# A change to a kernel

A Trainium2 kernel in raw Bass. Each change is traced through the code before it is run; then its result is given, and at the end why.

## The inputs

From the reference program:

~~~python
kernel_name = 'mk_conv_attn_hybrid_d4_conv_nhwc768_r4_4a4d87'
~~~

The reference program's inputs, by name, type and shape:

~~~text
x: float32 [4, 16, 16, 192]
L0_conv_ln1_w: float32 [192]
L0_conv_ln1_b: float32 [192]
L0_conv_qkv_w: float32 [192, 576]
L0_conv_qkv_b: float32 [576]
L0_conv_proj_w: float32 [192, 192]
L0_conv_proj_b: float32 [192]
L0_conv_rel_pos_h: float32 [27, 16]
L0_conv_rel_pos_w: float32 [27, 16]
L0_conv_ln2_w: float32 [192]
L0_conv_ln2_b: float32 [192]
L0_conv_fc1_w: float32 [192, 768]
L0_conv_fc1_b: float32 [768]
L0_conv_fc2_w: float32 [768, 192]
L0_conv_fc2_b: float32 [192]
L1_conv_w_qkv: float32 [192, 576]
L1_conv_b_qkv: float32 [576]
L1_conv_rel_pos_h: float32 [63, 16]
L1_conv_rel_pos_w: float32 [63, 16]
L1_conv_w_proj: float32 [192, 192]
L1_conv_b_proj: float32 [192]
L2_attn_wq: float32 [192, 192]
L2_attn_bq: float32 [192]
L2_attn_wk: float32 [192, 192]
L2_attn_bk: float32 [192]
L2_attn_wv: float32 [192, 192]
L2_attn_bv: float32 [192]
L2_attn_wo: float32 [192, 192]
L2_attn_bo: float32 [192]
L2_ffn_norm1_w: float32 [192]
L2_ffn_w_qkv: float32 [192, 288]
L2_ffn_w_out: float32 [192, 192]
L2_ffn_norm2_w: float32 [192]
L2_ffn_w_router: float32 [192, 16]
L2_ffn_w_gate_up: float32 [16, 192, 768]
L2_ffn_w_down: float32 [16, 384, 192]
L3_attn_w_q: float32 [192, 192]
L3_attn_w_k: float32 [192, 192]
L3_attn_w_v: float32 [192, 192]
L3_attn_w_o: float32 [192, 192]
L3_attn_w_ln1: float32 [192]
L3_attn_w_ln2: float32 [192]
L3_attn_w_ffn_w1: float32 [768, 192]
L3_attn_w_ffn_w2: float32 [192, 768]
L3_attn_w_ffn_w3: float32 [768, 192]
L3_ffn_Wg_s: float32 [1, 192, 384]
L3_ffn_Wu_s: float32 [1, 192, 384]
L3_ffn_Wd_s: float32 [1, 384, 192]
L3_ffn_Wg_r: float32 [8, 192, 384]
L3_ffn_Wu_r: float32 [8, 192, 384]
L3_ffn_Wd_r: float32 [8, 384, 192]
L3_ffn_W_router: float32 [192, 8]
L3_ffn_expert_bias: float32 [8]
~~~

## The kernel

This version passes the check below. Parts that the changes do not touch are left out, as marked.

~~~python
from contextlib import ExitStack, contextmanager
import concourse.bass as bass
from concourse import mybir
F32 = mybir.dt.float32
BF16 = mybir.dt.bfloat16
I32 = mybir.dt.int32
U32 = mybir.dt.uint32
ALU = mybir.AluOpType
ACT = mybir.ActivationFunctionType
AX = mybir.AxisListType
IMAGES, SIDE, C = 4, 16, 192
TOKENS = SIDE * SIDE
P = 128
TILES = IMAGES * TOKENS // P
PAIR = 2
PT = PAIR * TOKENS // P
PN = PAIR * TOKENS
HEADS, HD = 12, 16
CH = C // 2
VW = HD + 1
WS = 14
WN = WS * WS
WINDOWS = 4
QSCALE = HD ** -0.5
# ... lines 25 to 29 left out
SORTED_TILES = {E: PICKS + E - 1 for E in (16, 8)}
SLOT_TILES = SORTED_TILES[16]
assert SLOT_TILES == SORTED_TILES[8] + TILES
WINDOW_BOX = [(0, 14, 0, 14), (0, 14, 14, 2), (14, 2, 0, 14), (14, 2, 14, 2)]
WINDOW_AT = [0, 196, 224, 252]
class Chain:
    def __init__(self, eng, sem):
        self.eng, self.sem, self.n = eng, sem, 0
    def free(self, ins):
        self.n += 1
        ins.then_inc(self.sem, 1)
    def wait(self):
        self.eng.wait_ge(self.sem, self.n)
# ... lines 43 to 49 left out
def stage(nc, names):
    sems = []
    def sem(name):
        sems.append(nc.alloc_semaphore(name=unique(names, name)))
        return sems[-1]
# ... lines 55 to 69 left out
    for _ in range(4):
# ... lines 71 to 98 left out
def dense(nc, out, lhs, rhs, n_rows=(CH, CH)):
    for k, rows in enumerate(n_rows):
        ins = nc.tensor.matmul(out, lhs(k, rows), rhs(k, rows), start=(k == 0), stop=(k == 1))
    return ins
BIASED = (CH, CH + 1)
def relative_setup(nc, env, w, windows):
    with stage(nc, env.names) as (block, sem):
# ... lines 106 to 108 left out
        def _(sp):
            for dst, src in w.loads:
                sp.dma_start(dst, src).then_inc(loaded, 16)
            sp.wait_ge(loaded, 16 * len(w.loads))
        @block.gpsimd
        def _(pool):
            chain = Chain(pool, filled)
# ... lines 116 to 121 stand in the diff
        if not windows:
            @block.tensor
            def _(pe):
                pe.wait_ge(loaded, 16 * len(w.loads))
                for n in range(2):
                    ins = nc.tensor.matmul(env.banks[0:CH, n, 0:TOKENS], w.rel[:, n, :], w.shrink[:, :],
                                           start=True, stop=True)
                ins.then_inc(win_made, 1)
        @block.vector
        def _(dve):
            chain = Chain(dve, steps)
            dve.wait_ge(loaded, 16 * len(w.loads))
# ... lines 134 to 150 left out
            chain.wait()
def relative_project(nc, env, w, ip, windows):
    R, xn, banks, ident = env.R, env.xn, env.banks, env.ident
    n_vjobs = 8 if windows else PT
    with stage(nc, env.names) as (block, sem):
        steps = sem("steps")
        normed, turned, xT_ready = sem("normed"), sem("turned"), sem("xT_ready")
# ... lines 158 to 163 stand in the diff
            chain(nc.vector.tensor_copy(R[:, :, :], env.X[:, bass.ds(ip * PT, PT), :]))
            if windows:
                normalise(nc, chain, env.s, xn, R, 1e-5, True)
            dve.sem_inc(normed, 1)
            if not windows:
# ... lines 169 to 172 left out
                chain.wait()
# ... lines 174 to 185 left out
                dve.sem_inc(affine_ready, 1)
            for g in range(6):
                dve.wait_ge(k_done, g + 1)
                src = banks[:, 4 + g % 4, :]
                if windows:
                    for n, (h0, nh, w0, nw) in enumerate(WINDOW_BOX):
                        real = src.rearrange("p (m a b) -> p m a b", m=PAIR, b=SIDE)[:, :, h0:h0 + nh, w0:w0 + nw]
                        dst = w.K[:, g, :, n * WN:(n + 1) * WN].rearrange("p m (a b) -> p m a b", b=WS)[:, :, 0:nh, 0:nw]
                        hot = w.hot[:, n * WN:(n + 1) * WN].rearrange("p (a b) -> p a b", b=WS)[:, None, 0:nh, 0:nw]
                        ins = nc.vector.tensor_tensor(dst, real, hot.to_broadcast([P, PAIR, nh, nw]), ALU.add)
                else:
                    for m in range(PAIR):
# ... lines 198 to 203 stand in the diff
            for c in range(2):
                act.wait_ge(turned, c + 1)
                if windows:
                    nc.scalar.activation(w.xT[0:CH, c, :], banks[0:CH, c, :], ACT.Identity,
                                         bias=w.nb[:, c:c + 1], scale=w.nw[:, c:c + 1]).then_inc(xT_ready, 1)
# ... lines 209 to 216 left out
            for a in range(2 + n_vjobs + 6):
                act.wait_ge(a_done, a + 1)
# ... lines 219 to 221 left out
                elif a < 2 + n_vjobs:
                    j = a - 2
                    if windows:
                        ins = nc.scalar.activation(w.V[0:98, 2 * j:2 * j + 2, :, 0:HD],
                                                   bank[0:98, 0:2 * C].rearrange("p (n h d) -> p n h d", n=2, d=HD), ACT.Copy)
# ... lines 227 to 240 stand in the diff
            @block.gpsimd
            def _(pool):
                chain = Chain(pool, xw_steps)
                pool.wait_ge(xT_ready, 2)
                for c in range(2):
                    for n, (h0, nh, w0, nw) in enumerate(WINDOW_BOX):
                        for m in range(PAIR):
                            src = w.xT[0:CH, c, m * TOKENS:(m + 1) * TOKENS].rearrange("p (a b) -> p a b", b=SIDE)
                            dst = w.xw[0:CH, c, m, n * WN:(n + 1) * WN].rearrange("p (a b) -> p a b", b=WS)
                            chain(nc.gpsimd.tensor_copy(dst[:, 0:nh, 0:nw], src[:, h0:h0 + nh, w0:w0 + nw]))
                pool.sem_inc(xw_ready, 1)
        @block.tensor
        def _(pe):
# ... lines 254 to 268 left out
            def values(j):
# ... lines 270 to 275 left out
                else:
                    for n in range(2):
                        m, at = divmod((2 * j + n) * 98, WINDOWS * WN)
                        ins = dense(nc, banks[0:98, a % 4, n * C:(n + 1) * C], lambda k, r: w.xw[0:r, k, m, at:at + 98],
                                    lambda k, r: w.wv[0:r, k, :], BIASED)
                ins.then_inc(a_done, 1)
# ... lines 282 to 287 stand in the diff
                for r in range(SIDE):
# ... lines 289 to 293 left out
                ins.then_inc(a_done, 1)
# ... lines 295 to 304 left out
class Layout:
# ... lines 306 to 313 stand in the diff
        return {"windows": WN, "full": TOKENS, "causal": (t + 1) * P}[self.kind]
    def chunk(self):
        return 98 if self.kind == "windows" else P
    def chunks(self, t):
        return self.width(t) // self.chunk()
    def parts(self, t):
# ... lines 320 to 331 stand in the diff
        h0, nh, w0, nw = WINDOW_BOX[window]
        if window == 0:
            h0, nh = 7 * t, 7
# ... lines 335 to 353 stand in the diff
        return self.w.V[:, m * 2 + c, h * self.w.kv_heads // HEADS, :]
def attend(nc, env, w, kind):
    R, banks, ident = env.R, env.banks, env.ident
    lay = Layout(kind, w)
    HP = HEADS // 2
    units = [(m, t, hp) for m in range(PAIR) for t in range(lay.tiles) for hp in range(HP)]
    U = len(units)
    ck = lay.chunk()
    with stage(nc, env.names) as (block, sem):
        scores_ready, max_ready, exp_ready = sem("scores_ready"), sem("max_ready"), sem("exp_ready")
        turned, copied, pv_done = sem("turned"), sem("copied"), sem("pv_done")
        normed, o_turned, OT_ready = sem("normed"), sem("o_turned"), sem("OT_ready")
        O_out, om_turned = sem("O_out"), sem("om_turned")
# ... lines 367 to 371 left out
        def S(u):
            return banks[:, u % 3, :].rearrange("p (h k) -> p h k", h=2)
        def PTb(u):
            return banks[:, 3 + u % 2, :].rearrange("p (s q) -> p s q", q=P)
        def O(tile):
            return banks[:, 5 + tile % 2, 0:3 * P].rearrange("p (g q) -> p g q", q=P)
        OM = banks[:, 7, 0:3 * P].rearrange("p (h d) -> p h d", d=32)
        @block.tensor
        def _(pe):
            for s in range(U + 9):
                if s < U:
# ... lines 383 to 397 stand in the diff
                    rows = lay.rows(t)
                    pe.wait_ge(exp_ready, u + 1)
                    if u >= 2:
                        pe.wait_ge(copied, u - 1)
                    for hh in range(2):
                        for c in range(lay.chunks(t)):
# ... lines 404 to 424 stand in the diff
                    rows = lay.rows(t)
                    pe.wait_ge(O_out, tile + 1)
# ... lines 427 to 452 left out
        def _(act):
            for s in range(U + 9):
# ... lines 455 to 465 left out
                tile = ends_tile(s - 4)
# ... lines 467 to 473 stand in the diff
                tile = ends_tile(s - 7)
                if tile is not None:
                    m, t, _ = units[s - 7]
                    act.wait_ge(o_turned, tile + 1)
                    for r0, rn, win in lay.parts(t):
                        for c in range(2):
                            src = banks[0:CH, 7, c * P + r0:c * P + r0 + rn]
# ... lines 481 to 486 left out
        def _(dve):
            chain = Chain(dve, steps)
            for s in range(U + 9):
                if s < U:
                    _, t, _ = units[s]
                    rows = lay.rows(t)
                    dve.wait_ge(scores_ready, s + 1)
# ... lines 494 to 498 left out
                if 0 <= u < U:
# ... lines 500 to 508 stand in the diff
                    rows = lay.rows(t)
# ... lines 510 to 513 left out
                    nc.vector.tensor_tensor(w.On[0:rows, tile % 2, :].rearrange("p (h d) -> p h d", d=HD),
                                            OM[0:rows, :, 0:HD],
                                            w.rsum[0:rows, tile % 2, :, None].to_broadcast([rows, HEADS, HD]),
                                            ALU.mult).then_inc(normed, 1)
                m = ends_image(s - 9)
                if m is not None:
                    dve.wait_ge(projected, m + 1)
                    r = R[:, 2 * m:2 * m + 2, :]
                    nc.vector.tensor_tensor(r, r, banks[:, 7, 0:2 * C].rearrange("p (t c) -> p t c", c=C),
                                            ALU.add).then_inc(added, 1)
            dve.wait_ge(added, PAIR)
# ... lines 525 to 529 left out
        chain(nc.vector.tensor_copy(x, env.R[:, :, :]))
# ... lines 531 to 542 stand in the diff
            chain(nc.vector.tensor_copy(R[:, :, :], env.X[:, bass.ds(ip * PT, PT), :]))
            normalise(nc, chain, env.s, xn, R, 1e-5, True)
            if base_ln:
                chain(nc.vector.tensor_copy(R[:, :, :], xn[:, :, :]))
# ... lines 547 to 615 stand in the diff
        @block.sync
        def _(sp):
            for dst, src in w.loads:
                sp.dma_start(dst, src).then_inc(loaded, 16)
            for dst, src in w.late_loads:
                sp.dma_start(dst, src).then_inc(w.late_loaded, 16)
            sp.wait_ge(loaded, 16 * len(w.loads))
        @block.gpsimd
        def _(pool):
            chain = Chain(pool, filled)
# ... lines 626 to 632 stand in the diff
    with stage(nc, env.names) as (block, sem):
# ... lines 634 to 637 left out
        def _(dve):
            chain = Chain(dve, steps)
            normalise(nc, chain, env.s, xn, R, 1e-5, not gated)
            dve.sem_inc(normed, 1)
# ... lines 642 to 690 left out
    R, xn, banks, ident, E = env.R, env.xn, env.banks, env.ident, w.experts
# ... lines 692 to 722 left out
        def _(pool):
            pool.wait_ge(normed, 1)
            nc.gpsimd.tensor_copy(w.M[:, bass.ds(ip * PT, PT), :], xn[:, :, :]).then_inc(kept, 1)
            pool.wait_ge(kept, 1)
        @block.scalar
        def _(act):
            for c in range(2):
                act.wait_ge(turned, c + 1)
                nc.scalar.activation(w.xT[0:CH, c, :], banks[0:CH, c, :],
                                     ACT.Identity if first else ACT.Copy,
                                     scale=w.nw2[:, c:c + 1] if first else 1.0).then_inc(xT_ready, 1)
            act.wait_ge(margin_ready, 1)
            nc.scalar.activation(w.margin[:, :], w.margin[:, :], ACT.Exp).then_inc(exp_done, 1)
        @block.tensor
        def _(pe):
            pe.wait_ge(normed, 1)
            turn_tiles(nc, banks, xn, ident, turned)
            pe.wait_ge(xT_ready, 2)
            for t in range(PT):
                ins = dense(nc, banks[:, 2, t * E:(t + 1) * E], lambda k, r: w.xT[0:r, k, t * P:(t + 1) * P],
                            lambda k, r: w.wr[0:r, k, :], w.r_rows)
            ins.then_inc(logits_done, 1)
def running_sum(nc, chain, bufs, n, at):
    src, dst = bufs
# ... lines 747 to 751 left out
        src, dst, s = dst, src, 2 * s
    return src
def sort_tokens(nc, env, w):
    banks, E = env.banks, w.experts
    with stage(nc, env.names) as (block, sem):
# ... lines 757 to 790 left out
        def _(pe):
            pe.wait_ge(picked, 1)
            hit = w.hit16[:, :, :].rearrange("p a e -> p (a e)")
            nc.tensor.matmul(banks[:, 0, 0:PICKS * E], env.above16[:, :], hit, start=True, stop=True)
            nc.tensor.matmul(banks[:, 1, 0:PICKS * E], env.ones16[:, :], hit, start=True, stop=True).then_inc(counted, 1)
        @block.gpsimd
        def _(pool):
            pool.wait_ge(env.slots_zeroed, 16)
            pool.wait_ge(slots_ready, 1)
            for a in range(PICKS):
                nc.gpsimd.indirect_dma_start(
# ... lines 802 to 807 stand in the diff
                sp.wait_ge(env.slots_zeroed, 16)
                dst = env.slots_in[SORTED_TILES[E] * P:, :].rearrange("(t p) c -> p t c", p=P)
                sp.dma_start(dst, w.M[:, :, :]).then_inc(shared_in, 16)
                sp.wait_ge(shared_in, 16)
# ... lines 812 to 826 left out
def experts(nc, env, w):
    banks, ident, E = env.banks, env.ident, w.experts
    NF = EF // P
    with stage(nc, env.names) as (block, sem):
# ... lines 831 to 842 left out
            def load(i, par, half):
                sp.wait_ge(x_turned, i + 1)
                sp.dma_start(w.xin[:, par, :], rows(env.slots_in, i)).then_inc(x_loaded[par], 16)
# ... lines 846 to 855 left out
        def _(pe):
# ... lines 857 to 891 left out
            pe.sem_inc(x_turned, 2)
# ... lines 893 to 899 stand in the diff
            def x_evacuate(i, par, half):
# ... lines 901 to 947 left out
        def _(pool):
            pool.wait_ge(y_stored[0], 16 * ((SLOT_TILES + 1) // 2))
            pool.wait_ge(y_stored[1], 16 * (SLOT_TILES // 2))
            for a in range(PICKS):
                nc.gpsimd.indirect_dma_start(
                    w.picked_y[:, a, :], None, env.slots_out[:, :],
                    bass.IndirectOffsetOnAxis(ap=w.slot_index[:, a:a + 1], axis=0)).then_inc(gathered[a // 4], 16)
class Env:
    pass
def build(nc, d, out):
    ctx = ExitStack()
    env = Env()
    env.names = {}
    def allocator(stack):
        def sb(name, shape, dt=F32):
            return stack.enter_context(nc.sbuf_tensor(unique(env.names, name), shape, dt))
        return sb
    with ctx:
        sb = allocator(ctx)
# ... lines 967 to 973 stand in the diff
        env.slots_in = nc.dram_tensor("slots_in", (SLOT_TILES * P, C), F32, kind="Internal").ap()
        env.slots_out = nc.dram_tensor("slots_out", (SLOT_TILES * P, C), F32, kind="Internal").ap()
        env.slots_zeroed = nc.alloc_semaphore(name="slots_zeroed")
        env.s = Scratch(sb)
        with stage(nc, env.names) as (block, sem):
            loaded, cast, cleared = sem("loaded"), sem("cast"), sem("cleared")
            @block.sync
            def _(sp):
                for dst, src in ((env.X[:], d["x"]), (env.ident[:], d["ident"]), (env.mask[:], d["mask"]),
                                 (env.iota[:], d["iota"])):
                    sp.dma_start(dst, src).then_inc(loaded, 16)
                sp.wait_ge(loaded, 64)
                sp.wait_ge(cleared, 3)
                sp.dma_start(env.slots_in.rearrange("(t p) c -> p t c", p=P),
                             env.zeros[:, None, :].to_broadcast([P, SLOT_TILES, C])).then_inc(env.slots_zeroed, 16)
            @block.vector
            def _(dve):
                nc.vector.memset(env.banks[:, :, :].rearrange("p a b -> p (a b)"), 0.0).then_inc(cleared, 1)
                nc.vector.memset(env.ones[:, :], 1.0).then_inc(cleared, 1)
                nc.vector.memset(env.zeros[:, :], 0.0).then_inc(cleared, 1)
# ... lines 994 to 1005 stand in the diff
        def loader(w, sb):
            w.loads = []
            def load(name, shape, key):
                t = sb(name, shape)
                w.loads.append((t[:], d[key]))
                return t
            return load
        for layer, windows in (("L0", True), ("L1", False)):
            with ExitStack() as stack:
                sb, w = allocator(stack), Env()
                attention_buffers(w, sb)
                load = loader(w, sb)
                w.wq, w.wk = load("wq", [CH + 1, 2, C], layer + "_wq"), load("wk", [CH + 1, 2, 6 * P], layer + "_wk")
                w.wv, w.wo = load("wv", [CH + 1, 2, C], layer + "_wv"), load("wo", [CH + 1, 2, C], layer + "_wo")
# ... lines 1020 to 1026 stand in the diff
                    w.win = load("win", [CH, 2, SIDE, 16], layer + "_win")
                    w.kpad = load("kpad", [P, 6], layer + "_kpad")
# ... lines 1029 to 1032 left out
                    w.K, w.V = sb("K", [P, 6, PAIR, WINDOWS * WN]), sb("V", [98, 8 * PAIR, HEADS, VW])
                    w.xw, w.hT = sb("xw", [CH + 1, 2, PAIR, WINDOWS * WN]), sb("hT", [P, FF // P, PN])
                else:
                    w.win = sb("win", [CH, 2, SIDE, 16])
                    w.rel, w.shrink = load("rel", [63, 2, CH], "L1_rel"), load("shrink", [63, TOKENS], "shrink")
                    w.gavg = load("gavg", [CH, CH], "gavg")
                    w.K, w.V = sb("K", [P, 6, PAIR, TOKENS]), sb("V", [P, PT, HEADS, VW])
# ... lines 1040 to 1051 left out
                            def _(dve):
                                store_residual(nc, Chain(dve, steps), env, ip, False)
        for layer in ("L2a", "L2f", "L3a"):
            experts_stack = ExitStack()
            x = expert_buffers(allocator(experts_stack), nc, d, layer) if layer != "L2a" else None
            with ExitStack() as stack:
                sb, w = allocator(stack), Env()
# ... lines 1059 to 1074 stand in the diff
                    w.w2 = load("w2", [P, FF // P, C], "L3a_w2")
                    w.hT, w.sg = sb("hT", [P, FF // P, PN]), sb("sg", [P, 2, PN])
# ... lines 1077 to 1090 left out
                            def _(dve):
                                store_residual(nc, Chain(dve, steps), env, ip, False)
# ... lines 1093 to 1102 left out
                        def _(pool):
                            chain = Chain(pool, filled)
                            chain(nc.gpsimd.memset(x.xT[CH:CH + 1, 1, :], 1.0))
                            chain(nc.gpsimd.memset(x.tile_expert[:, SORTED_TILES[x.experts]:], x.experts))
# ... lines 1107 to 1121 left out
            def _(sp):
                sp.dma_start(out, env.X[:]).then_inc(written, 16)
                sp.wait_ge(written, 16)
def expert_buffers(sb, nc, d, layer):
    x = Env()
    x.experts, name = (16, "L2f") if layer == "L2f" else (8, "L3f")
# ... lines 1128 to 1132 left out
    x.loads = [(x.wr[:], d[name + "_wr"])]
    x.nw2 = None
    if not x.shared:
# ... lines 1136 to 1145 stand in the diff
    x.logits, x.margin, x.g0, x.g1 = sb("logits", [P, PT, n]), sb("margin", [P, PT]), sb("g0", [P, PT]), sb("g1", [P, PT])
    x.top, x.topi = sb("top", [P, PT, 8]), sb("topi", [P, PT, 8], U32)
# ... lines 1148 to 1152 left out
    x.sum_a, x.sum_b, x.slots = (sb(name, [P, PICKS, n]) for name in ("sum_a", "sum_b", "slots"))
# ... lines 1154 to 1162 left out
def _chunked(np, w, b=None):
    a = np.zeros((CH + 1, 2, w.shape[1]), np.float32)
    a[0:CH] = w.reshape(2, CH, -1).transpose(1, 0, 2)
# ... lines 1166 to 1171 stand in the diff
    out = np.zeros(a.shape[:-1] + (6, 2, 4, HD), np.float32)
    out[..., 1, :] = a.reshape(a.shape[:-1] + (6, 2, HD))
# ... lines 1174 to 1182 left out
    at = (np.arange(n_out, dtype=np.float32) + np.float32(0.5)) * inv - np.float32(0.5)
# ... lines 1184 to 1186 left out
def _constants(np):
# ... lines 1188 to 1200 left out
    window = [(r, k) for r in range(WS) for k in range(WS)]
    c["L0_hot"] = _one_hot_rows(np, window * WINDOWS)
    c["L1_hot"] = _one_hot_rows(np, [(r, k) for r in range(SIDE) for k in range(SIDE)])
    at = np.arange(SIDE)[:, None] - np.arange(SIDE)[None, :] + SIDE - 1
    c["shrink"] = _shrink(np, 63, 2 * SIDE - 1)[:, at.reshape(-1)]
# ... lines 1206 to 1214 stand in the diff
    a["x"] = i["x"].reshape(-1, C)
    for layer, p, names in (("L0", "L0_conv_", ("qkv_w", "qkv_b", "proj_w", "proj_b")),
                            ("L1", "L1_conv_", ("w_qkv", "b_qkv", "w_proj", "b_proj"))):
        w, b, wo, bo = (i[p + n] for n in names)
# ... lines 1219 to 1224 left out
    at = row[:, None] - np.arange(WS)[None, :] + WS - 1
    win = np.zeros((6, HD, 2, SIDE, 16), np.float32)
# ... lines 1227 to 1230 left out
    for n in ("ln1_w", "ln1_b", "ln2_w", "ln2_b"):
        a["L0_" + n] = _columns(i["L0_conv_" + n])
# ... lines 1233 to 1248 stand in the diff
    a["L3a_w2"] = i["L3_attn_w_ffn_w2"].T.reshape(FF // P, P, C).transpose(1, 0, 2)
# ... lines 1250 to 1256 left out
def kernel(**inputs):
# ... lines 1258 to 1262 left out
    dram = {k: nc.dram_tensor("in_" + k, v.shape, F32, kind="ExternalInput").ap() for k, v in arrays.items()}
# ... lines 1264 to 1268 left out
~~~

## The check

Each version is built for the chip and then run in the instruction-level simulator with its race detector on. The run must end, and the outputs must be finite and agree with the reference within bounds. A version can fail by a data race, a semaphore race, a deadlock, NaN or inf, wrong values, a read of memory that it has not written, or a refusal by the build. The simulator fills memory that was never written with NaN and refuses most reads of bytes that still belong to an earlier tile.

## Change 1, to the kernel above

~~~diff
--- before.py
+++ after.py
@@ -116,6 +116,8 @@
             chain(nc.gpsimd.memset(w.V[:, :, :, HD:VW], 1.0))
             chain(nc.gpsimd.memset(w.xT[CH:CH + 1, 1, :], 1.0))
             chain(nc.gpsimd.memset(w.OT[CH:CH + 1, 1, :], 1.0))
+            chain(nc.gpsimd.memset(w.Q[64:P, 0::2, :], 0.0))
+            chain(nc.gpsimd.memset(w.Q[0:64, 1::2, :], 0.0))
             if windows:
                 chain(nc.gpsimd.memset(w.xw[0:CH, :, :, :], 0.0))
                 chain(nc.gpsimd.memset(w.xw[CH:CH + 1, 1, :, :], 1.0))
@@ -158,6 +160,17 @@
         stats_ready, group_ready, affine_ready = sem("stats_ready"), sem("group_ready"), sem("affine_ready")
         xw_ready, xw_steps = sem("xw_ready"), sem("xw_steps")
         a_done, a_out, k_done, k_out = sem("a_done"), sem("a_out"), sem("k_done"), sem("k_out")
+        odd_out = sem("odd_out")
+        def queries_out(copy, g, half):
+            rows = slice(64 * half, 64 * half + 64)
+            bank, q = banks[rows, (2 + n_vjobs + g) % 4, :], w.Q[rows, 2 * g + half, :]
+            if not windows:
+                return copy(q, bank)
+            for n, (h0, nh, w0, nw) in enumerate(WINDOW_BOX):
+                src = bank.rearrange("p (m a b) -> p m a b", m=PAIR, b=SIDE)[:, :, h0:h0 + nh, w0:w0 + nw]
+                dst = q.rearrange("p (m t) -> p m t", m=PAIR)[:, :, WINDOW_AT[n]:WINDOW_AT[n] + nh * nw]
+                ins = copy(dst.rearrange("p m (a b) -> p m a b", b=nw), src)
+            return ins
         @block.vector
         def _(dve):
             chain = Chain(dve, steps)
@@ -198,6 +211,10 @@
                         ins = nc.vector.tensor_tensor(w.K[:, g, m, :], src[:, m * TOKENS:(m + 1) * TOKENS],
                                                       w.hot[:, :], ALU.add)
                 ins.then_inc(k_out, 1)
+            for g in range(6):
+                dve.wait_ge(a_done, 2 + n_vjobs + g + 1)
+                queries_out(nc.vector.tensor_copy, g, 1).then_inc(odd_out, 1)
+            dve.wait_ge(odd_out, 6)
             dve.wait_ge(k_out, 6)
         @block.scalar
         def _(act):
@@ -227,14 +244,8 @@
                     else:
                         ins = nc.scalar.activation(w.V[:, j, :, 0:HD], bank[:, 0:C].rearrange("p (h d) -> p h d", d=HD),
                                                    ACT.Copy)
-                elif windows:
-                    for n, (h0, nh, w0, nw) in enumerate(WINDOW_BOX):
-                        src = bank.rearrange("p (m a b) -> p m a b", m=PAIR, b=SIDE)[:, :, h0:h0 + nh, w0:w0 + nw]
-                        dst = w.Q[:, a - 2 - n_vjobs, :].rearrange("p (m t) -> p m t", m=PAIR)
-                        dst = dst[:, :, WINDOW_AT[n]:WINDOW_AT[n] + nh * nw].rearrange("p m (a b) -> p m a b", b=nw)
-                        ins = nc.scalar.activation(dst, src, ACT.Copy)
                 else:
-                    ins = nc.scalar.activation(w.Q[:, a - 2 - n_vjobs, :], bank, ACT.Copy)
+                    ins = queries_out(nc.scalar.copy, a - 2 - n_vjobs, 0)
                 ins.then_inc(a_out, 1)
             act.wait_ge(a_out, 2 + n_vjobs + 6)
         if windows:
@@ -282,6 +293,8 @@
             def relative(g):
                 a = 2 + n_vjobs + g
                 pe.wait_ge(a_out, a - 3)
+                if g >= 4:
+                    pe.wait_ge(odd_out, g - 3)
                 row, c = 32 * (g % 3), g // 3
                 q = w.qT[row:row + 32, c, :].rearrange("p (m a b) -> p m a b", m=PAIR, b=SIDE)
                 o = banks[:, a % 4, :].rearrange("p (m a b) -> p m a b", m=PAIR, b=SIDE)
@@ -306,8 +319,8 @@
     def __init__(self, kind, w):
         self.kind, self.w = kind, w
         self.tiles = 3 if kind == "windows" else 2
-        self.slots = 3 if kind == "causal" else 2
-        self.slot_rows = 32 if kind == "causal" else 64
+        self.rows_in = CH if kind == "causal" else P
+        self.group = 6 if kind == "causal" else 2
     def rows(self, t):
         return P if self.kind != "windows" else (98, 98, 68)[t]
     def width(self, t):
@@ -320,12 +333,6 @@
         if self.kind != "windows":
             return [(0, P, 0)]
         return [(0, 98, 0)] if t < 2 else [(32 * (n - 1), WINDOW_BOX[n][1] * WINDOW_BOX[n][3], n) for n in (1, 2, 3)]
-    def heads(self, hp):
-        h = hp % self.slots + 2 * self.slots * (hp // self.slots)
-        return h, h + self.slots
-    def rows_of(self, h):
-        r0 = self.slot_rows * (h % self.slots)
-        return slice(r0, r0 + (HD if self.kind == "causal" else self.slot_rows)), h // self.slots
     def tokens(self, ap, m, t, window):
         if self.kind != "windows":
             return ap[:, m * TOKENS + t * P:m * TOKENS + (t + 1) * P]
@@ -335,19 +342,18 @@
         a = ap[:, m * TOKENS:(m + 1) * TOKENS].rearrange("p (a b) -> p a b", b=SIDE)
         return a[:, h0:h0 + nh, w0:w0 + nw]
     def q(self, m, t, h, window):
-        rows, g = self.rows_of(h)
-        q = self.w.Q[rows, g, :]
+        q = self.w.Q[0:self.rows_in, h, :]
         if self.kind != "windows":
             return self.tokens(q, m, t, window)
         at = m * TOKENS + (98 * t if window == 0 else WINDOW_AT[window])
         return q[:, at:at + (98 if window == 0 else WINDOW_BOX[window][1] * WINDOW_BOX[window][3])]
     def k(self, m, t, h, window):
-        rows, g = self.rows_of(h)
+        g = h // self.group
         if self.kind == "causal":
-            return self.w.K[rows, g, m * TOKENS:m * TOKENS + self.width(t)]
+            return self.w.K[:, g, m * TOKENS:m * TOKENS + self.width(t)]
         if self.kind == "full":
-            return self.w.K[rows, g, m, :]
-        return self.w.K[rows, g, m, window * WN:(window + 1) * WN]
+            return self.w.K[:, g, m, :]
+        return self.w.K[:, g, m, window * WN:(window + 1) * WN]
     def v(self, m, h, c, window):
         if self.kind == "windows":
             return self.w.V[0:98, m * 8 + window * 2 + c, h, :]
@@ -383,15 +389,34 @@
                     m, t, hp = units[s]
                     if s >= 3:
                         pe.wait_ge(exp_ready, s - 2)
-                    for hh, h in enumerate(lay.heads(hp)):
+                    for hh in range(2):
+                        h = 2 * hp + hh
                         for r0, rn, win in lay.parts(t):
                             ins = nc.tensor.matmul(S(s)[r0:r0 + rn, hh, 0:lay.width(t)], lay.q(m, t, h, win),
                                                    lay.k(m, t, h, win), start=True, stop=(kind != "causal"),
                                                    skip_group_check=(kind == "causal"))
-                        if kind == "causal":
-                            ins = nc.tensor.matmul(S(s)[:, hh, t * P:(t + 1) * P], env.ident16[:, :], env.mask16[:, :],
-                                                   start=False, stop=True, skip_group_check=True)
-                    ins.then_inc(scores_ready, 1)
+                    if kind != "causal":
+                        ins.then_inc(scores_ready, 1)
+                u = s - 3
+                if 0 <= u < U and u % 2 == 1:
+                    m, t, hp = units[u]
+                    tile = u // HP
+                    pe.wait_ge(copied, u + 1)
+                    if hp == 1 and tile >= 2:
+                        pe.wait_ge(O_out, tile - 1)
+                    for r0, rn, win in lay.parts(t):
+                        for c in range(lay.chunks(t)):
+                            for j in range(4):
+                                h = 2 * hp - 2 + j
+                                ins = nc.tensor.matmul(O(tile)[32 * j:32 * j + VW, h // 4, r0:r0 + rn],
+                                                       lay.v(m, h, c, win),
+                                                       w.PT[0:ck, (u - 1 + j // 2) % 4, j % 2 * lay.chunks(t) + c, r0:r0 + rn],
+                                                       start=(c == 0), stop=(c == lay.chunks(t) - 1))
+                    ins.then_inc(pv_done, 1)
+                if s < U and kind == "causal":
+                    t = units[s][1]
+                    nc.tensor.matmul(S(s)[:, :, t * P:(t + 1) * P], env.ident16[:, :], env.mask16[:, :, :],
+                                     start=False, stop=True, skip_group_check=True).then_inc(scores_ready, 1)
                 u = s - 2
                 if 0 <= u < U:
                     m, t, hp = units[u]
@@ -404,21 +429,6 @@
                             ins = nc.tensor.transpose(PTb(u)[0:ck, hh * lay.chunks(t) + c, 0:rows],
                                                       w.Pr[0:rows, u % 3, hh, c * ck:(c + 1) * ck], ident[0:rows, 0:rows])
                     ins.then_inc(turned, 1)
-                u = s - 3
-                if 0 <= u < U:
-                    m, t, hp = units[u]
-                    tile = u // HP
-                    pe.wait_ge(copied, u + 1)
-                    if hp == 0 and tile >= 2:
-                        pe.wait_ge(O_out, tile - 1)
-                    for hh, h in enumerate(lay.heads(hp)):
-                        for r0, rn, win in lay.parts(t):
-                            for c in range(lay.chunks(t)):
-                                ins = nc.tensor.matmul(O(tile)[32 * (h % 4):32 * (h % 4) + VW, h // 4, r0:r0 + rn],
-                                                       lay.v(m, h, c, win),
-                                                       w.PT[0:ck, u % 2, hh * lay.chunks(t) + c, r0:r0 + rn],
-                                                       start=(c == 0), stop=(c == lay.chunks(t) - 1))
-                    ins.then_inc(pv_done, 1)
                 tile = ends_tile(s - 5)
                 if tile is not None:
                     m, t, _ = units[s - 5]
@@ -467,7 +477,7 @@
                 if tile is not None:
                     _, t, _ = units[s - 4]
                     rows = lay.rows(t)
-                    act.wait_ge(pv_done, s - 4 + 1)
+                    act.wait_ge(pv_done, (s - 4 + 1) // 2)
                     if tile >= 2:
                         act.wait_ge(om_turned, tile - 1)
                     nc.scalar.activation(w.Os[:, tile % 2, :, 0:rows], O(tile)[:, :, 0:rows], ACT.Copy).then_inc(O_out, 1)
@@ -500,9 +510,9 @@
                     _, t, _ = units[u]
                     rows, n = lay.rows(t), 2 * lay.chunks(t)
                     dve.wait_ge(turned, u + 1)
-                    if u >= 2:
-                        dve.wait_ge(pv_done, u - 1)
-                    nc.vector.tensor_copy(w.PT[0:ck, u % 2, 0:n, 0:rows], PTb(u)[0:ck, 0:n, 0:rows]).then_inc(copied, 1)
+                    if u >= 4:
+                        dve.wait_ge(pv_done, u // 2 - 1)
+                    nc.vector.tensor_copy(w.PT[0:ck, u % 4, 0:n, 0:rows], PTb(u)[0:ck, 0:n, 0:rows]).then_inc(copied, 1)
                 tile = ends_tile(s - 6)
                 if tile is not None:
                     _, t, _ = units[s - 6]
@@ -531,12 +541,15 @@
 def causal_project(nc, env, w, ip, base_ln, inner_rms, rope):
     R, xn, banks, ident = env.R, env.xn, env.banks, env.ident
     NKV = w.kv_heads
-    NQK = HEADS + NKV
+    products = [(n, c, sw) for n in range(2) for c in range(2) for sw in range(2 if rope else 1)]
+    per = 2 if rope else 1
     with stage(nc, env.names) as (block, sem):
         steps = sem("steps")
         normed, turned, xT_ready = sem("normed"), sem("turned"), sem("xT_ready")
-        qk_done, v_done, v_out = sem("qk_done"), sem("v_done"), sem("v_out")
-        spread, qk_turned, qk_out = sem("spread"), sem("qk_turned"), sem("qk_out")
+        product_done, v_done, v_out = sem("product_done"), sem("v_done"), sem("v_out")
+        rotated, Q_out, bank_read = sem("rotated"), sem("Q_out"), sem("bank_read")
+        def bank(i):
+            return banks[0:CH, 2 + i % 6, :]
         @block.vector
         def _(dve):
             chain = Chain(dve, steps)
@@ -547,69 +560,65 @@
             if inner_rms is not None:
                 normalise(nc, chain, env.s, xn, R, inner_rms, False)
             dve.sem_inc(normed, 1)
-            for t in range(PT):
-                dve.wait_ge(qk_done, t + 1)
-                ps = banks[:, t, 0:NQK * HD].rearrange("p (h d) -> p h d", d=HD)
-                if t >= 2:
-                    dve.wait_ge(qk_turned, t - 1)
-                qs, ks = w.spread[:, t % 2, 0], w.spread[:, t % 2, 1]
-                if rope:
-                    cos = w.cos[:, t % 2, None, :].to_broadcast([P, NQK, HD])
-                    sin = w.sin[:, t % 2, None, :].to_broadcast([P, NQK, HD])
-                    chain.free(nc.vector.tensor_tensor(w.ra[:, :, :], ps, cos, ALU.mult))
-                    chain.free(nc.vector.tensor_tensor(w.rb[:, :, 0::2], ps[:, :, 1::2], sin[:, :, 0::2], ALU.mult))
-                    chain.free(nc.vector.tensor_tensor(w.rb[:, :, 1::2], ps[:, :, 0::2], sin[:, :, 1::2], ALU.mult))
+            if rope:
+                halves = lambda ap: ap.rearrange("p (m q) -> p m q", m=PAIR)
+                for i in range(0, len(products), 2):
+                    n, c, _ = products[i]
+                    dve.wait_ge(product_done, i + 2)
+                    cos = w.cos[:, None, :].to_broadcast([CH, PAIR, TOKENS])
+                    sin = w.sin[:, None, :].to_broadcast([CH, PAIR, TOKENS])
+                    dst = w.qT[:, c, :] if n == 0 else w.K[:, c, :]
+                    chain.free(nc.vector.tensor_tensor(halves(dst), halves(bank(i)), cos, ALU.mult))
+                    chain.free(nc.vector.tensor_tensor(halves(w.rb[:, :]), halves(bank(i + 1)), sin, ALU.mult))
                     chain.wait()
-                    chain.free(nc.vector.tensor_tensor(qs[:, :, 0:HD], w.ra[:, 0:HEADS, :], w.rb[:, 0:HEADS, :], ALU.add))
-                    if NKV == HEADS:
-                        chain.free(nc.vector.tensor_tensor(ks[:, :, 0:HD], w.ra[:, HEADS:, :], w.rb[:, HEADS:, :], ALU.add))
-                    else:
-                        rep = HEADS // NKV
-                        for j in range(rep):
-                            chain.free(nc.vector.tensor_tensor(ks[:, j::rep, 0:HD], w.ra[:, HEADS:, :], w.rb[:, HEADS:, :],
-                                                               ALU.add))
-                else:
-                    chain.free(nc.vector.tensor_copy(qs[:, :, 0:HD], ps[:, 0:HEADS, :]))
-                    chain.free(nc.vector.tensor_copy(ks[:, :, 0:HD], ps[:, HEADS:, :]))
-                chain.wait()
-                dve.sem_inc(spread, 1)
+                    dve.sem_inc(bank_read, 2)
+                    chain(nc.vector.tensor_tensor(dst, dst, w.rb[:, :], ALU.add))
+                    dve.sem_inc(rotated, 1)
+            else:
+                for c in range(2):
+                    dve.wait_ge(product_done, 2 + c + 1)
+                    chain.free(nc.vector.tensor_copy(w.K[:, c, :], bank(2 + c)))
+            for c in range(2):
+                dve.wait_ge(rotated if rope else product_done, c + 1)
+                src = w.qT[:, c, :] if rope else bank(c)
+                for j in range(3):
+                    chain.free(nc.vector.tensor_scalar(w.Q[:, 6 * c + j, :], src, w.own[:, j:j + 1], None, ALU.mult))
+            chain.wait()
         @block.scalar
         def _(act):
             for c in range(2):
                 act.wait_ge(turned, c + 1)
                 nc.scalar.activation(w.xT[0:CH, c, :], banks[0:CH, c, :], ACT.Copy if w.nw is None else ACT.Identity,
                                      scale=1.0 if w.nw is None else w.nw[:, c:c + 1]).then_inc(xT_ready, 1)
-            for t in range(PT):
-                act.wait_ge(v_done, t + 1)
-                nc.scalar.activation(w.V[:, t, :, 0:HD],
-                                     banks[:, 4 + t, 0:NKV * HD].rearrange("p (h d) -> p h d", d=HD), ACT.Copy).then_inc(v_out, 1)
-            for t in range(PT):
-                act.wait_ge(qk_turned, t + 1)
-                nc.scalar.activation(w.Q[:, :, t * P:(t + 1) * P], banks[0:CH, t, :].rearrange("p (g q) -> p g q", g=4),
-                                     ACT.Copy, scale=QSCALE)
-                nc.scalar.activation(w.K[:, :, t * P:(t + 1) * P], banks[0:CH, 4 + t, :].rearrange("p (g q) -> p g q", g=4),
-                                     ACT.Copy).then_inc(qk_out, 1)
-            act.wait_ge(qk_out, PT)
+            for c in range(2):
+                act.wait_ge(rotated if rope else product_done, c + 1)
+                src = w.qT[:, c, :] if rope else bank(c)
+                for j in range(3, 6):
+                    nc.scalar.activation(w.Q[:, 6 * c + j, :], src, ACT.Identity,
+                                         scale=w.own[:, j:j + 1]).then_inc(Q_out, 1)
+            for b in range(2):
+                act.wait_ge(v_done, b + 1)
+                nc.scalar.activation(w.V[:, 2 * b:2 * b + 2, :, 0:HD].rearrange("p t h d -> p (t h) d"),
+                                     banks[:, b, 0:2 * NKV * HD].rearrange("p (t h d) -> p (t h) d", t=2, d=HD),
+                                     ACT.Copy).then_inc(v_out, 1)
+            act.wait_ge(v_out, 2)
+            act.wait_ge(Q_out, 6)
         @block.tensor
         def _(pe):
             pe.wait_ge(normed, 1)
             turn_tiles(nc, banks, xn, ident, turned)
             pe.wait_ge(xT_ready, 2)
+            for i, (n, c, sw) in enumerate(products):
+                if i >= 6:
+                    pe.wait_ge(bank_read, i - 5)
+                at = ((n * per + sw) * 2 + c) * CH
+                dense(nc, bank(i), lambda k, r: w.wqk[0:r, k, at:at + CH], lambda k, r: w.xT[0:r, k, :],
+                      w.in_rows).then_inc(product_done, 1)
             for t in range(PT):
-                x = lambda k, r: w.xT[0:r, k, t * P:(t + 1) * P]
-                dense(nc, banks[:, t, 0:NQK * HD], x, lambda k, r: w.wqkv[0:r, k, 0:NQK * HD],
-                      w.in_rows).then_inc(qk_done, 1)
-                dense(nc, banks[:, 4 + t, 0:NKV * HD], x, lambda k, r: w.wqkv[0:r, k, NQK * HD:],
-                      w.in_rows).then_inc(v_done, 1)
-            for t in range(PT):
-                pe.wait_ge(spread, t + 1)
-                pe.wait_ge(v_out, t + 1)
-                for g in range(4):
-                    for n in range(2):
-                        ins = nc.tensor.transpose(banks[0:CH, 4 * n + t, g * P:(g + 1) * P],
-                                                  w.spread[:, t % 2, n, 3 * g:3 * g + 3, :].rearrange("p h d -> p (h d)"),
-                                                  ident[:, :])
-                ins.then_inc(qk_turned, 1)
+                ins = dense(nc, banks[:, t // 2, t % 2 * NKV * HD:(t % 2 + 1) * NKV * HD],
+                            lambda k, r: w.xT[0:r, k, t * P:(t + 1) * P], lambda k, r: w.wv[0:r, k, :], w.in_rows)
+                if t % 2 == 1:
+                    ins.then_inc(v_done, 1)
 def causal_setup(nc, env, w):
     with stage(nc, env.names) as (block, sem):
         loaded, filled = sem("loaded"), sem("filled")
@@ -626,7 +635,6 @@
             chain(nc.gpsimd.memset(w.V[:, :, :, HD:VW], 1.0))
             chain(nc.gpsimd.memset(w.xT[CH:CH + 1, 1, :], 1.0))
             chain(nc.gpsimd.memset(w.OT[CH:CH + 1, 1, :], 1.0))
-            chain(nc.gpsimd.memset(w.spread[:, :, :, :, HD:], 0.0))
 def feed_forward(nc, env, w, ip, gated):
     R, xn, banks, ident = env.R, env.xn, env.banks, env.ident
     NF = FF // P
@@ -802,6 +810,11 @@
                     env.slots_in[:, :], bass.IndirectOffsetOnAxis(ap=w.slot_index[:, a:a + 1], axis=0),
                     w.M[:, a // 2, :], None).then_inc(scattered, 16)
             pool.wait_ge(scattered, 16 * PICKS)
+        if w.last_loads:
+            @block.sync
+            def _(sp):
+                for dst, src in w.last_loads:
+                    sp.dma_start(dst, src).then_inc(w.experts_loaded, 16)
         if w.shared:
             @block.sync
             def _(sp):
@@ -893,7 +906,7 @@
             pe.sem_inc(gu_done, 2)
             pe.sem_inc(h_turned, 2)
             pe.sem_inc(down_done, 2)
-            pe.wait_ge(w.experts_loaded, 16 * len(w.expert_loads))
+            pe.wait_ge(w.experts_loaded, 16 * (len(w.expert_loads) + len(w.last_loads)))
             pipeline(pe, SLOT_TILES, ((turn, 0), (up, 1), (turn_hidden, 2), (down, 3)))
         @block.scalar
         def _(act):
@@ -967,7 +980,7 @@
         env.banks = ctx.enter_context(nc.psum_tensor("banks", [P, 8, BANK], F32))
         env.X, env.R, env.xn = sb("X", [P, TILES, C]), sb("R", [P, PT, C]), sb("xn", [P, PT, C])
         env.ident, env.mask = sb("ident", [P, P]), sb("mask", [P, P])
-        env.ident16, env.mask16 = sb("ident16", [P, P], BF16), sb("mask16", [P, P], BF16)
+        env.ident16, env.mask16 = sb("ident16", [P, P], BF16), sb("mask16", [P, 2, P], BF16)
         env.ones, env.iota = sb("ones", [1, P]), sb("iota", [P, SLOT_TILES + 1])
         env.above16, env.ones16 = sb("above16", [P, P], BF16), sb("ones16", [P, P], BF16)
         env.zeros = sb("zeros", [P, C])
@@ -994,12 +1007,12 @@
                 nc.vector.memset(env.ones16[:, :], 1.0).then_inc(cleared, 1)
                 dve.wait_ge(loaded, 64)
                 nc.vector.tensor_copy(env.ident16[:, :], env.ident[:, :]).then_inc(cast, 1)
-                nc.vector.tensor_copy(env.mask16[:, :], env.mask[:, :]).then_inc(cast, 1)
+                nc.vector.tensor_copy(env.mask16[:, :, :], env.mask[:, None, :].to_broadcast([P, 2, P])).then_inc(cast, 1)
                 nc.vector.tensor_scalar(env.above16[:, :], env.mask[:, :], 0.0, None, ALU.is_lt).then_inc(cast, 1)
                 dve.wait_ge(cast, 3)
                 dve.wait_ge(cleared, 4)
         def attention_buffers(w, sb):
-            w.Pr, w.PT = sb("Pr", [P, 3, 2, TOKENS]), sb("PT", [P, 2, 4, P])
+            w.Pr, w.PT = sb("Pr", [P, 3, 2, TOKENS]), sb("PT", [P, 4, 4, P])
             w.nmax, w.rsum = sb("nmax", [P, 4, 2]), sb("rsum", [P, 2, HEADS])
             w.Os = sb("Os", [P, 2, 3, P])
             w.On, w.OT, w.xT = sb("On", [P, 2, C]), sb("OT", [CH + 1, 2, PN]), sb("xT", [CH + 1, 2, PN])
@@ -1020,7 +1033,7 @@
                 w.hot = load("hot", [P, WINDOWS * WN if windows else TOKENS], layer + "_hot")
                 w.qslot, w.odd = load("qslot", [CH, 2, HD], "qslot"), load("odd", [CH, 2], "odd")
                 w.bd, w.qT = sb("bd", [CH, 2, SIDE, 2, 32]), sb("qT", [CH, 2, PN])
-                w.Q = sb("Q", [P, 6, PN])
+                w.Q = sb("Q", [P, HEADS, PN])
                 w.in_rows = w.out_rows = BIASED
                 w.kv_heads = HEADS
                 if windows:
@@ -1059,16 +1072,21 @@
                 attention_buffers(w, sb)
                 load = loader(w, sb)
                 w.kv_heads = 3 if layer == "L2f" else HEADS
-                nqkv = (HEADS + 2 * w.kv_heads) * HD
-                w.wqkv, w.wo = load("wqkv", [CH + 1, 2, nqkv], layer + "_wqkv"), load("wo", [CH + 1, 2, C], layer + "_wo")
+                w.wqk = load("wqk", [CH + 1, 2, 2 * C if layer == "L2a" else 4 * C], layer + "_wqk")
+                w.wv = load("wv", [CH + 1, 2, w.kv_heads * HD], layer + "_wv")
+                w.wo, w.own = load("wo", [CH + 1, 2, C], layer + "_wo"), load("own", [CH, 6], "own")
                 w.in_rows = w.out_rows = BIASED if layer == "L2a" else (CH, CH)
-                w.Q, w.K = sb("Q", [CH, 4, PN]), sb("K", [CH, 4, PN])
-                w.V, w.spread = sb("V", [P, PT, w.kv_heads, VW]), sb("spread", [P, 2, 2, HEADS, 32])
+                if layer == "L2f":
+                    w.Q = x.gu[:, x.experts - 4:, :, :].rearrange("p e k f -> p (e k f)").rearrange("p (h n) -> p h n", h=HEADS)
+                else:
+                    w.Q = sb("Q", [CH, HEADS, PN])
+                w.K = sb("K", [CH, 2, PN])
+                w.V = sb("V", [P, PT, w.kv_heads, VW])
                 w.nw, w.late_loads = None, []
                 if layer != "L2a":
                     w.nw = load("nw", [CH, 2], layer + "_norm1")
-                    w.cos, w.sin = load("cos", [P, 2, HD], "cos"), load("sin", [P, 2, HD], "sin")
-                    w.ra, w.rb = (sb(n, [P, HEADS + w.kv_heads, HD]) for n in ("ra", "rb"))
+                    w.cos, w.sin = load("cos", [CH, TOKENS], "cos"), load("sin", [CH, TOKENS], "sin")
+                    w.qT, w.rb = sb("qT", [CH, 2, PN]), sb("rb", [CH, PN])
                 if layer == "L3a":
                     w.fnw = load("fnw", [CH, 2], "L3a_norm2")
                     w.w1, w.w3 = load("w1", [CH + 1, 2, FF], "L3a_w1"), load("w3", [CH + 1, 2, FF], "L3a_w3")
@@ -1136,10 +1154,12 @@
         x.nw2 = sb("nw2", [CH, 2])
         x.loads.append((x.nw2[:], d["L2f_norm2"]))
     x.gu, x.dn = sb("gu", [CH, x.stored, 2, 2 * EF]), sb("dn", [P, x.stored, EF // P, C])
-    x.expert_loads = []
+    x.expert_loads, x.last_loads = [], []
     for e in range(0, x.stored, 4):
+        loads = x.last_loads if n == 16 and e == n - 4 else x.expert_loads
         e = slice(e, min(e + 4, x.stored))
-        x.expert_loads += [(x.gu[:, e], d[name + "_gu"][:, e]), (x.dn[:, e], d[name + "_dn"][:, e])]
+        loads.append((x.gu[:, e], d[name + "_gu"][:, e]))
+        x.expert_loads.append((x.dn[:, e], d[name + "_dn"][:, e]))
     x.experts_loaded = nc.alloc_semaphore(name=name + "_experts_loaded")
     x.M = sb("M", [P, TILES, C])
     x.expert, x.weight = sb("expert", [P, TILES, 2]), sb("weight", [P, TILES, 2])
@@ -1166,6 +1186,8 @@
     if b is not None:
         a[CH, 1] = b
     return a
+def _swapped(w):
+    return w.reshape(w.shape[0], -1, 2)[:, :, ::-1].reshape(w.shape)
 def _columns(v):
     return v.reshape(2, CH).T
 def _padded_keys(np, a):
@@ -1206,9 +1228,9 @@
     inv = (1.0 / 10000.0 ** (np.arange(0, HD, 2, dtype=np.float32) / HD)).astype(np.float32)
     ang = np.arange(TOKENS, dtype=np.float32)[:, None] * inv[None, :]
     cos, sin = np.cos(ang), np.sin(ang)
-    cos = np.stack([cos, cos], -1).reshape(2, P, HD).transpose(1, 0, 2)
-    sin = np.stack([-sin, sin], -1).reshape(2, P, HD).transpose(1, 0, 2)
-    c["cos"], c["sin"] = cos.astype(np.float32), sin.astype(np.float32)
+    cos, sin = np.stack([cos, cos], -1).reshape(TOKENS, HD), np.stack([-sin, sin], -1).reshape(TOKENS, HD)
+    c["cos"], c["sin"] = (np.tile(a.T, (CH // HD, 1)).astype(np.float32) for a in (cos, sin))
+    c["own"] = np.kron(np.eye(CH // HD), np.full((HD, 1), QSCALE)).astype(np.float32)
     return c
 def _lay_out(np, i):
     a = _constants(np)
@@ -1233,16 +1255,22 @@
     a["L0_w1"] = _chunked(np, i["L0_conv_fc1_w"], i["L0_conv_fc1_b"])
     a["L0_w2"] = i["L0_conv_fc2_w"].reshape(FF // P, P, C).transpose(1, 0, 2)
     a["L0_b2"] = i["L0_conv_fc2_b"].reshape(1, C)
-    a["L2a_wqkv"] = _chunked(np, np.concatenate([i["L2_attn_w" + n].T for n in "qkv"], 1),
-                             np.concatenate([i["L2_attn_b" + n] for n in "qkv"]))
+    a["L2a_wqk"] = _chunked(np, np.concatenate([i["L2_attn_w" + n].T for n in "qk"], 1),
+                            np.concatenate([i["L2_attn_b" + n] for n in "qk"]))
+    a["L2a_wv"] = _chunked(np, i["L2_attn_wv"].T, i["L2_attn_bv"])
     a["L2a_wo"] = _chunked(np, i["L2_attn_wo"].T, i["L2_attn_bo"])
-    a["L2f_wqkv"] = _chunked(np, i["L2_ffn_w_qkv"])
+    q, k, v = np.split(i["L2_ffn_w_qkv"], [C, C + 3 * HD], 1)
+    k = np.repeat(k.reshape(C, 3, HD), HEADS // 3, 1).reshape(C, C)
+    a["L2f_wqk"] = _chunked(np, np.concatenate([q, _swapped(q), k, _swapped(k)], 1))
+    a["L2f_wv"] = _chunked(np, v)
     a["L2f_wo"] = _chunked(np, i["L2_ffn_w_out"])
     a["L2f_norm1"], a["L2f_norm2"] = _columns(i["L2_ffn_norm1_w"]), _columns(i["L2_ffn_norm2_w"])
     a["L2f_wr"] = _chunked(np, i["L2_ffn_w_router"])
     a["L2f_gu"] = i["L2_ffn_w_gate_up"].reshape(16, 2, CH, 2 * EF).transpose(2, 0, 1, 3)
     a["L2f_dn"] = i["L2_ffn_w_down"].reshape(16, EF // P, P, C).transpose(2, 0, 1, 3)
-    a["L3a_wqkv"] = _chunked(np, np.concatenate([i["L3_attn_w_" + n].T for n in "qkv"], 1))
+    q, k, v = (i["L3_attn_w_" + n].T for n in "qkv")
+    a["L3a_wqk"] = _chunked(np, np.concatenate([q, _swapped(q), k, _swapped(k)], 1))
+    a["L3a_wv"] = _chunked(np, v)
     a["L3a_wo"] = _chunked(np, i["L3_attn_w_o"].T)
     a["L3a_norm1"], a["L3a_norm2"] = _columns(i["L3_attn_w_ln1"]), _columns(i["L3_attn_w_ln2"])
     a["L3a_w1"], a["L3a_w3"] = _chunked(np, i["L3_attn_w_ffn_w1"].T), _chunked(np, i["L3_attn_w_ffn_w3"].T)
~~~

### Trace

1. The hunks, in order.
- `relative_setup`: GpSimd zeroes `w.Q[64:P, 0::2]` and `w.Q[0:64, 1::2]`.
- `relative_project`: `queries_out` splits the Q evacuation; ScalarE takes partitions 0-63, VectorE 64-127; new `odd_out`, awaited in `relative(g)`.
- `Layout`: `rows_in`, `group`; q and k use the full row range.
- `attend`: heads `2*hp+hh`; PV for two units at odd u; one mask matmul over both heads, issued after PV; `pv_done` counts halve; `w.PT` has 4 slots.
- `causal_project`: rewritten; products in banks 2-7, V in banks 0-1; `product_done`, `rotated`, `Q_out`, `bank_read`.
- `causal_setup`: `spread` memset removed.
- `sort_tokens`/`experts`: `last_loads`, larger `experts_loaded` wait.
- `build`: `mask16` [P,2,P], Q [.,12,PN], L2f `w.Q` aliases `x.gu[:, 12:]`, new `wqk`, `wv`, `own`, `qT`, and `cos`, `sin`, `rb` in new shapes.
- Host layouts to match.

2. Relative Q. Head 2g holds rows 0-63 and head 2g+1 rows 64-127; the memsets cover the complements, so every Q byte has a writer. Job a = 2+n_vjobs+g uses bank a%4. `relative(4)` reuses the bank of g=0 and waits `odd_out >= 1`; g=5 waits 2. ScalarE is covered by `a_out >= a-3`. The two readers touch one bank in quadrants 0-1 and 2-3. The Trainium skill, "PSUM — Partial Sum Buffer", states that different quadrants of one bank run clean. No conflict here.

3. Can `odd_out` deadlock? VectorE runs its `queries_out` loop after all six `k_done` waits. If the PE issued `relative(4)` before the last key job, a cycle would form. The PE job order (lines 295-304) is left out and is not judged.

4. `attend` counts, U = 24 (36 for windows). PV at u=1 (s=4) waits `copied >= 2`, reads slots 0 and 1, heads 0-3 into `O[..., 0, ...]`; hp=3 gives heads 4-7, hp=5 heads 8-11. The copy for u=4 overwrites slot 0 and waits `pv_done >= 1`; u=5 waits 1 and overwrites slot 1, read by that same PV; u=23 waits 10, and units 18/19 are PV number 10. ScalarE at u=5 waits 3, at u=23 waits 12 = U/2. The first write of O(tile) is at hp==1, where the `O_out` wait now sits. Counts agree.

5. PV accumulation. The four j groups are interleaved over c in one bank, but `32*j` puts each in its own quadrant, so `start=(c == 0)` clears only its own bits. Parts run one after another. Closed by the row offset.

6. The causal mask matmul. Before, each head did its score matmul with `start=True` and then its mask with `start=False`. Now both score matmuls come first, into one bank `banks[:, u % 3, :]`, partitions 0-127:
- hh=0, `start=True`: clears the bits of the whole bank on all four quadrants, writes columns 0..width-1, sets those bits.
- hh=1, `start=True`: clears the bits of the whole bank again, writes columns 256..256+width-1.
- mask, `start=False`, output `S(s)[:, :, t*P:(t+1)*P]`: t=0 gives columns 0-127 and 256-383; t=1 gives 128-255 and 384-511.
Does head hh=0 still accumulate? The same PSUM page states that a second first-flagged matmul in the same bank and quadrant clears the first group's bits, so the next unflagged matmul overwrites instead of adding, with no error. PV between them targets banks 5-6 and sets nothing in banks 0-2. `skip_group_check=True` stands on all three matmuls. So for every even head the diagonal 128×128 block becomes the mask alone; odd heads get scores plus mask.

7. What follows? For t=0 an even head's scores are the mask values: one value for allowed keys, a negative one for masked keys (`is_lt` 0.0 on `env.mask` marks them). The mask added onto scores worked in the passing version, so the row maximum is the allowed value and the exponentials are finite, with a nonzero sum in the ones column. The result is a plain average of V over allowed keys; for t=1 half the keys lose their scores. Six of twelve heads in L2a, L2f and L3a come out finite and wrong on every schedule, with no detector involved.

8. Mask operand. `env.mask16[:, :, :]` is 256 moving columns into a strided output inside one bank, within the 512 limit. `cast` still counts 3.

9. `causal_project`, no rope (L2a): products 0-1 are q in banks 2-3, products 2-3 are k in banks 4-5; `at` = 0, 96, 192, 288, inside 2*C = 384. VectorE copies K from banks 4 and 5 after `product_done >= 3, 4`, then reads `bank(c)` three times after `product_done >= c+1`. ScalarE reads the same `bank(c)` three times after `product_done >= c+1`. Both read partitions 0-95 of bank 2, then bank 3, and no semaphore links them. Is that a conflict? The PSUM page counts a ScalarE read against a VectorE read on one bank and quadrant as a collision, on the same bytes too. ScalarE starts at `product_done >= 1`, VectorE only after count 4 and two copies, so overlap in time depends on the schedule, yet no line orders the pair. This stage runs before the first causal `attend`.

10. Whether the race detector flags two unordered reads is not stated: the check names unordered accesses and bank conflicts, and the Trainium skill does not say how the simulator treats read against read. Neither access writes, so the values stay right in a simulator that lets it through.

11. Rope path: 8 products; i=6 reuses bank 2 after `bank_read >= 1`, which arrives as +2 after `chain.wait()`; i=7 waits 2 for bank 3. A wait for 1 on a step of 2 is met only by the first increment. `at` tops out at (3*2+1)*96 = 672, ending at 768 = 4*C. `rb` is rewritten only after `chain(add)`, taken to wait as its use before `sem_inc` implies. ScalarE reads `qT` from SBUF after `rotated`. V goes to banks 0-1 after `xT_ready >= 2`; 2*192 = 384 columns fit.

12. Alias: `gu[:, 12:]` spans 4 experts when `stored` is 16; 12*512 = 6144 elements need EF = 384. EF is left out. The last loads go out in `sort_tokens`, after attention, and the PE waits for the full count. Two `@block.sync` bodies do not meet, since `last_loads` fills only for n == 16, where `nw2` shows a non-shared layer. SBUF totals cannot be formed; Q grows by 12 KiB, PT by 4 KiB.

13. Ranking. The unordered ScalarE/VectorE reads of banks 2-3 in L2a come first in time, but report only if the detector counts read pairs. The overwrite of even-head scores in step 6 is certain on every schedule and shows only at the comparison. The version should fail; wrong finite values are the likelier report, with a bank conflict as the close alternative.

Verdict before the run: it gives wrong values (chance of passing: 4 in 100).

### Result

The version failed with a data race.

~~~text
PsumBankConflict: PSUM bank conflict (core 0): DVE READ(banks) and the earlier Activation READ(banks) both use PSUM bank 2, partitions 0-31, and nothing orders them: the earlier instruction is Activation instruction #441 and engine DVE is only synchronized with Activation instructions through #438.
Prior Instruction I-3785 : ACT Activation out=[dt.float32@Q_3_set+2560:[[6144, 96], [1, 512]]] in=[dt.float32@banks_set+1024:[[4096, 96], [1, 512]], 0, dt.float32@own_set+5:[[6, 96], [1, 1]], 0] func=ActivationFunctionType.Identity  update:S[Q_out]++1
Current Instruction I-3768 : DVE TensorScalarPtr wait:S[product_done]>=1 out=[dt.float32@Q_3_set:[[6144, 96], [1, 512]]] in=[dt.float32@banks_set+1024:[[4096, 96], [1, 512]], dt.float32@own_set:[[6, 96], [1, 1]]] op0=AluOpType.mult reverse0=False op1=AluOpType.bypass reverse1=False apply_transpose=False is_tensor_scalar_addr=False is_scalar_tensor_tensor=False is_tensor_tensor_scan=False negate_second_output=False  update:S[steps_9]++1
  F
~~~

## Trying a fix

Step 9 found it: the message pairs Activation #441 (`own` column 5) with DVE's `own` column 0 read, both on bank 2, ordered only through #438. DVE needs `Q_out` counts before each bank. Step 6 holds too: head 1's start clears head 0's bits, so only the first should start.

~~~diff
--- before.py
+++ after.py
@@ -394,5 +394,5 @@
                         for r0, rn, win in lay.parts(t):
                             ins = nc.tensor.matmul(S(s)[r0:r0 + rn, hh, 0:lay.width(t)], lay.q(m, t, h, win),
-                                                   lay.k(m, t, h, win), start=True, stop=(kind != "causal"),
+                                                   lay.k(m, t, h, win), start=(kind != "causal" or hh == 0), stop=(kind != "causal"),
                                                    skip_group_check=(kind == "causal"))
                     if kind != "causal":
@@ -580,5 +580,5 @@
                     chain.free(nc.vector.tensor_copy(w.K[:, c, :], bank(2 + c)))
             for c in range(2):
-                dve.wait_ge(rotated if rope else product_done, c + 1)
+                dve.wait_ge(rotated if rope else Q_out, c + 1 if rope else 3 * c + 3)
                 src = w.qT[:, c, :] if rope else bank(c)
                 for j in range(3):
~~~

`Q_out` reaches 3 after ScalarE's bank 2 reads and 6 after bank 3; ScalarE waits for nothing from VectorE there, so no cycle forms. VectorE has already waited for `product_done >= 4`. In causal attention head 0 clears the bank, head 1 overwrites clear columns, and the mask adds to both. Left-out step offsets, with the causal `scores_ready` now behind PV, could hide a deadlock; numeric and space totals remain lesser risks. Chance of passing: 81 in 100.

The patched version passed the check.

The pass confirms that the report is gone and that the left-out step offsets hide no deadlock. It does not test the `start` hunk alone, and the patched version was not run on a chip. The `Q_out` waits cure the shared reads at both banks. They give up the two engines' overlap on one q bank; VectorE may still copy K, or read bank 2 while ScalarE reads bank 3.

## Why change 1 failed

The message bears out the rule that the Trainium skill, "PSUM — Partial Sum Buffer", gives: two engines on one bank and quadrant with nothing ordering them conflict, reads included. On a chip, overlapping readers raise an error and mostly get wrong data. Before the change, VectorE read the q and k products first, and the chain `spread`, transposes, `qk_turned` stood before ScalarE's read of those banks; the V banks were read by ScalarE alone.

The trace in hindsight. Step 9 found the pair exactly. Step 13 then ranked it below the wrong values. Step 10 said "Whether the race detector flags two unordered reads is not stated", and step 13 said they "report only if the detector counts read pairs". The assumption was that a detector may pass two reads. Step 10's clause "the check names unordered accesses and bank conflicts" is false as to bank conflicts: the printed check names a data race and no bank conflict, and it is the result that reports the conflict as a data race. Step 9 had already cited the skill rule that read against read on one bank and quadrant collides. Its remark that overlap in time "depends on the schedule" is true; the report rests on the missing order, not on overlap in time. A fault met in `causal_project` stops the run before any comparison.

Two smaller statements are also wrong, and neither bears on the report. Step 1 calls the `experts_loaded` wait larger, but its count is unchanged: one `gu` load only moves from `expert_loads` to `last_loads`, and the wait adds the two lengths. Step 12 says that Q grows by 12 KiB per partition. That holds for L0 and L1. In L2a and L3a `w.Q` goes from 4 to 12 blocks of `PN`, which is 16 KiB more, and in L2f it takes no buffer of its own.

Step 6's fault holds by the skill's rule, though its effect was not run. The patched version does not have it: in causal attention `start=(kind != "causal" or hh == 0)` flags only the first head's score matmul.

To carry over. When a change splits a PSUM evacuation between ScalarE and VectorE, list the bank and quadrants each engine reads; a shared bank and quadrant with nothing ordering the two engines' accesses is a conflict even for two reads. The same rule covers their writes, and TensorE's writes against either engine. Rank it ahead of a value fault in a later stage.
